# A change to a kernel

A Trainium2 kernel in Tile for eight cores. Each change is traced through the code before it is run; then its result is given, and at the end why.

## The inputs

From the reference program:

~~~python
kernel_name = 'mk_seq_postln_d2_jaxref_r8_2ad373'
~~~

The reference program's inputs, by name, type and shape, before any split over the cores:

~~~text
L0_attn_x: bfloat16 [1, 1024, 256]
L0_attn_Wq: bfloat16 [16, 256, 16]
L0_attn_bq: bfloat16 [16, 16]
L0_attn_Wk: bfloat16 [16, 256, 16]
L0_attn_bk: bfloat16 [16, 16]
L0_attn_Wv: bfloat16 [16, 256, 16]
L0_attn_bv: bfloat16 [16, 16]
L0_attn_Wo: bfloat16 [256, 256]
L0_attn_bo: bfloat16 [256]
L0_ffn_w_router: bfloat16 [8, 256]
L0_ffn_wg: bfloat16 [8, 128, 256]
L0_ffn_wu: bfloat16 [8, 128, 256]
L0_ffn_wd: bfloat16 [8, 256, 128]
L0_ffn_sw_gate: bfloat16 [512, 256]
L0_ffn_sw_up: bfloat16 [512, 256]
L0_ffn_sw_down: bfloat16 [256, 512]
L0_ffn_gate_w: bfloat16 [1, 256]
L1_attn_wq: bfloat16 [256, 256]
L1_attn_wk: bfloat16 [256, 256]
L1_attn_wv: bfloat16 [256, 256]
L1_attn_wo: bfloat16 [256, 256]
L1_ffn_Wg: bfloat16 [256, 4]
L1_ffn_bg: bfloat16 [4]
L1_ffn_W1: bfloat16 [4, 256, 1024]
L1_ffn_W2: bfloat16 [4, 1024, 256]
~~~

## The kernel

This version passes the check below.

~~~python
import numpy as np
import concourse.bass as bass
from concourse import mybir
F32 = mybir.dt.float32
F16 = mybir.dt.float16
BF16 = mybir.dt.bfloat16
I32 = mybir.dt.int32
AF = mybir.ActivationFunctionType
OP = mybir.AluOpType
AX = mybir.AxisListType
CORES = ("core_a", "core_b", "hbm")
GROUPS = [list(range(8))]
SAFE_SQ = 3600.0
def input_shard_spec():
    spec = {}
    for n in ("L0_attn_Wq", "L0_attn_Wk", "L0_attn_Wv"):
        spec[n] = (CORES, None, None)
    for n in ("L0_attn_bq", "L0_attn_bk", "L0_attn_bv"):
        spec[n] = (CORES, None)
    return spec
def _rope_tables():
    inv = 1.0 / 10000.0 ** (np.arange(0, 16, 2, dtype=np.float32) / 16)
    ang = np.arange(1024, dtype=np.float32)[:, None] * inv[None]
    cos = np.ones((16, 1024), dtype=np.float32)
    sin = np.zeros((16, 1024), dtype=np.float32)
    cos[:8], sin[:8] = np.cos(ang).T, np.sin(ang).T
    rope = np.stack([np.tile(cos, (8, 1)), np.tile(sin, (8, 1))], axis=1)
    rope = rope.reshape(128, 2, 8, 128).transpose(2, 0, 1, 3)
    return np.ascontiguousarray(rope.reshape(8 * 128, 256))
class Banks:
    def __init__(self, pool, turn):
        self.pool, self.turn, self.made = pool, turn, 0
    def tile(self, shape, dtype, tag=None, name=None, at=None):
        if at is None:
            at = {"acc": 4, "acc2": 5}.get(tag)
        if at is None:
            at = self.turn[0]
            self.turn = self.turn[1:] + self.turn[:1]
        self.made += 1
        return self.pool.tile(shape, dtype, tag=f"{name}{tag}{self.made}", name=f"{name}_{self.made}", offset=2048 * at)
def kernel(tc, ins, outs):
    nc = tc.nc
    out = outs[0]
    V, A, G, PE, SP = nc.vector, nc.scalar, nc.gpsimd, nc.tensor, nc.sync
    rope_d = nc.inline_tensor(_rope_tables(), name="rope_tables")
    PSUM = bass.MemoryType.PSUM
    with (
        tc.tile_pool(name="consts", bufs=1) as cp,
        tc.tile_pool(name="work", bufs=1) as wp,
        tc.tile_pool(name="pt", bufs=5) as ptp,
        tc.tile_pool(name="ps", bufs=1, space=PSUM) as psp,
        tc.manual_schedule(engines={mybir.EngineType.PE, mybir.EngineType.Activation, mybir.EngineType.DVE, mybir.EngineType.SP, mybir.EngineType.Pool}),
    ):
        ps_big, ps_s, ps_acc, ps_m = Banks(psp, [0, 3]), Banks(psp, [0, 2]), Banks(psp, []), Banks(psp, [7])
        T = SP.dma_start_transpose
        xT = wp.tile([128, 2, 1024], BF16, name="xT")
        raw = {n: cp.tile([128, 2, 2, 16], BF16, name="raw_" + n) for n in ("Wq", "Wk", "Wv")}
        wqk = cp.tile([128, 2, 8, 16], BF16, name="wqk")
        bvb = cp.tile([128, 32], BF16, name="bvb")
        brow = cp.tile([128, 128], BF16, name="brow")
        def load_raw(n):
            SP.dma_start(out=raw[n][:].rearrange("p h k d -> p (h k) d"), in_=ins["L0_attn_" + n].rearrange("h (k p) d -> p (h k) d", p=128))
        load_raw("Wq")
        load_raw("Wk")
        T(xT[:, :, 0:512], ins["L0_attn_x"][0, 0:512, :])
        scratch = cp.tile([128, 512], BF16, name="scratch")
        V.memset(brow[:], 0.0)
        V.memset(scratch[:], 0.0)
        V.memset(wqk[:], 0.0)
        bcols = brow[0:1, :].rearrange("o (j h d) -> o j h d", j=2, h=2)
        G.dma_start(out=bcols[:, 0, :, 0:16], in_=ins["L0_attn_bq"][:, :].rearrange("(o h) d -> o h d", o=1))
        G.dma_start(out=bcols[:, 1, :, 0:16], in_=ins["L0_attn_bk"][:, :].rearrange("(o h) d -> o h d", o=1))
        T(xT[:, :, 512:1024], ins["L0_attn_x"][0, 512:1024, :])
        load_raw("Wv")
        SP.dma_start(out=bvb[:], in_=ins["L0_attn_bv"][:, :].rearrange("h d -> (h d)").rearrange("(o f) -> o f", o=1).to_broadcast([128, 32]))
        ones_c = cp.tile([128, 1], BF16, name="ones_c")
        V.memset(ones_c[:], 1.0)
        warm = cp.tile([128, 1], F32, name="warm")
        A.activation(warm[:], scratch[:, 0:1], AF.Exp)
        qbd0 = cp.tile([128, 2, 1024], F16, name="qbd0")
        kT = cp.tile([128, 1024], F16, name="kT")
        V.memset(kT[:], 0.0)
        V.memset(qbd0[:], 0.0)
        idb = cp.tile([128, 128], BF16, name="idb")
        G.memset(idb[:], 1.0)
        G.affine_select(out=idb[:], in_=idb[:], pattern=[[-1, 128]], base=0, channel_multiplier=1, compare_op=OP.is_equal, fill=0.0)
        v0 = wp.tile([128, 8, 2, 17], F16, name="v0")
        G.memset(v0[:], 1.0)
        tri = cp.tile([128, 128], BF16, name="tri")
        G.memset(tri[:], 1.0)
        G.affine_select(out=tri[:], in_=tri[:], pattern=[[1, 128]], base=0, channel_multiplier=-1, compare_op=OP.is_ge, fill=0.0)
        idh = cp.tile([128, 128], F16, name="idh")
        G.tensor_copy(idh[:], idb[:])
        hm = cp.tile([128, 8, 128], F16, name="hm")
        G.memset(hm[:], 1.0)
        G.affine_select(out=hm[:], in_=hm[:], pattern=[[-16, 8], [0, 128]], base=0, channel_multiplier=1, compare_op=OP.is_ge, fill=0.0)
        G.affine_select(out=hm[:], in_=hm[:], pattern=[[16, 8], [0, 128]], base=15, channel_multiplier=-1, compare_op=OP.is_ge, fill=0.0)
        hmask = hm[:, :, 0]
        ones_r = cp.tile([1, 128], BF16, name="ones_r")
        G.memset(ones_r[:], 1.0)
        mhalf = cp.tile([128, 1], F32, name="mhalf")
        G.memset(mhalf[:], -0.5)
        idf = cp.tile([128, 128], F32, name="idf")
        G.tensor_copy(idf[:], idb[:])
        spare = []
        def pe_warm(n, cols, at=None):
            if at is not None:
                spare[:] = [ps_s.tile([128, 512], F32, name="pwarm", at=at)]
            for _ in range(n):
                PE.matmul(spare[0][:, 0:cols], lhsT=scratch[:, 0:128], rhs=scratch[:, 0:cols], start=True, stop=True)
        pe_warm(7, 512, at=0)
        wgT = cp.tile([128, 2, 8, 128], BF16, name="wgT")
        wuT = cp.tile([128, 2, 8, 128], BF16, name="wuT")
        sgT = cp.tile([128, 2, 4, 128], BF16, name="sgT")
        suT = cp.tile([128, 2, 4, 128], BF16, name="suT")
        wdT = cp.tile([128, 8, 2, 128], BF16, name="wdT")
        sdT = cp.tile([128, 4, 2, 128], BF16, name="sdT")
        T(sgT[:].rearrange("p k b i -> p k (b i)"), ins["L0_ffn_sw_gate"][:, :])
        T(suT[:].rearrange("p k b i -> p k (b i)"), ins["L0_ffn_sw_up"][:, :])
        l1n, l1T = {}, {}
        def l1_transpose(n, copy, where=(ps_m, "m")):
            l1T[n] = cp.tile([128, 2, 256], BF16, name=n + "T")
            transpose_blocks([l1n[n][:, b, k * 128:(k + 1) * 128] for k in range(2) for b in range(2)], l1T[n][:].rearrange("p k (b i) -> p (k b) i", b=2), copy, where)
        wgr = cp.tile([128, 2, 8], BF16, name="wgr")
        G.memset(wgr[:], 0.0)
        late = lambda: SP.dma_start(out=wgr[:, :, 0:4], in_=ins["L1_ffn_Wg"].rearrange("(k p) e -> p k e", p=128))
        bg = cp.tile([1, 8], BF16, name="bg")
        G.memset(bg[:], -3.0e38)
        late2 = lambda: SP.dma_start(out=bg[:, 0:4], in_=ins["L1_ffn_bg"][:].rearrange("(o f) -> o f", o=1))
        st6 = wp.tile([128, 9], F32, name="st6")
        G.memset(st6[:], 0.0)
        G.memset(st6[:, 8:9], 256 * 1e-5)
        msk = wp.tile([128, 9], F32, name="msk")
        G.memset(msk[:, 8:9], 0.5)
        v1 = wp.tile([128, 2, 136], F16, name="v1")
        G.memset(v1[:], 1.0)
        w1 = cp.tile([128, 4, 2, 1024], BF16, name="w1")
        w2 = cp.tile([128, 4, 8, 256], BF16, name="w2")
        def transpose_blocks(blocks, dst, copy, where=(ps_m, "m")):
            ps = where[0].tile([128, len(blocks), 128], BF16, tag=where[1], name="tp")
            for i, b in enumerate(blocks):
                PE.transpose(ps[:, i, :], b, idb[:])
            copy(dst, ps[:])
        def vcopy(o, i):
            V.tensor_copy(o, i)
        def acopy(o, i):
            A.copy(o, i)
        def normalize(acc, dst, n):
            r = wp.tile([128, n], F32, name="rden", bufs=2)
            V.reciprocal(r[:], acc[:, :, 16])
            V.tensor_tensor(dst, acc[:, :, 0:16], r[:].unsqueeze(2).to_broadcast([128, n, 16]), op=OP.mult)
        def peaks(nq, nk, n, at):
            pn = ps_m.tile([16, 2, 128], F32, name="pn", at=at)
            PE.matmul(pn[0:n, 0, :], lhsT=nq, rhs=idb[:], start=True, stop=True)
            PE.matmul(pn[0:n, 1, :], lhsT=nk, rhs=idb[:], start=True, stop=True)
            return pn
        def exceeds(pn, n, name, at):
            mx = wp.tile([16, 2], F32, name=name + "_mx")
            V.tensor_reduce(mx[0:n], pn[0:n], axis=AX.X, op=OP.max)
            if n == 1:
                fl = wp.tile([1, 1], I32, name=name)
                V.tensor_scalar(fl[:], mx[0:1, 0:1], mx[0:1, 1:2], 16.0 * SAFE_SQ, op0=OP.mult, op1=OP.is_gt)
                return fl
            big = wp.tile([16, 1], BF16, name=name + "_big")
            V.tensor_scalar(big[0:n], mx[0:n, 0:1], mx[0:n, 1:2], 16.0 * SAFE_SQ, op0=OP.mult, op1=OP.is_gt)
            pc = ps_m.tile([1, 1], F32, name="pcnt", at=at)
            PE.matmul(pc[:], lhsT=big[0:n], rhs=ones_c[0:n, :], start=True, stop=True)
            fl = wp.tile([1, 1], I32, name=name)
            V.tensor_scalar(fl[:], pc[:], 0.5, None, op0=OP.is_gt)
            return fl
        def exact_head(ps, scores, values, dst, mask):
            scores(ps)
            s = wp.tile([128, 1024], F32, name="x_s")
            if mask is None:
                V.tensor_copy(s[:], ps[:])
            else:
                V.tensor_tensor(s[:], ps[:], mask, op=OP.add)
            m = wp.tile([128, 1], F32, name="x_m")
            V.tensor_reduce(m[:], s[:], axis=AX.X, op=OP.max)
            V.tensor_scalar(m[:], m[:], -0.25, None, op0=OP.mult)
            p = wp.tile([128, 8, 128], BF16, name="x_p")
            A.activation(p[:].rearrange("p a b -> p (a b)"), s[:], AF.Exp, bias=m[:], scale=0.25)
            pT = wp.tile([128, 8, 128], BF16, name="x_pT")
            transpose_blocks([p[:, i, :] for i in range(8)], pT[:], vcopy)
            a = ps_m.tile([128, 1, 17], F32, tag="m", name="x_a")
            for i in range(8):
                PE.matmul(a[:, 0, :], lhsT=pT[:, i, :], rhs=values(i), start=i == 0, stop=i == 7)
            normalize(a[:], dst.unsqueeze(1), 1)
        bqk = cp.tile([128, 1], F32, name="bqk")
        def qk(c0, n, at):
            pq = ps_m.tile([128, n], F32, name="pq", at=at)
            for k in range(2):
                PE.matmul(pq[:], lhsT=wqk[:, k].rearrange("p j d -> p (j d)"), rhs=xT[:, k, c0:c0 + n], start=k == 0, stop=k == 1)
            return pq
        def values(half):
            pv = ps_m.tile([128, 4, 2, 16], F32, tag="m", name="pv")
            for t in range(4):
                tok = slice(512 * half + 128 * t, 512 * half + 128 * t + 128)
                for k in range(2):
                    PE.matmul(pv[:, t], lhsT=xT[:, k, tok], rhs=raw["Wv"][:, :, k, :], start=k == 0, stop=k == 1)
            V.tensor_tensor(v0[:, 4 * half:4 * half + 4, :, 0:16], pv[:], bvb[:].rearrange("p (h d) -> p h d", h=2).unsqueeze(1).to_broadcast([128, 4, 2, 16]), op=OP.add)
        def put_k(c0, ps):
            V.tensor_scalar(kT[0:64, c0:c0 + ps.shape[1]], ps[64:128, :], bqk[64:128, :], None, op0=OP.add)
        def put_q(h, c0, ps, eng):
            r = slice(32 * h, 32 * h + 32)
            dst, src = qbd0[r, h, c0:c0 + ps.shape[1]], ps[r, :]
            if eng is A:
                A.activation(dst, src, AF.Identity, bias=bqk[r, :])
            else:
                V.tensor_scalar(dst, src, bqk[r, :], None, op0=OP.add)
        segs = [
            [(0, 0, 4)], [(1, 1, 3), (3, 3, 1)], [(2, 2, 2), (4, 4, 2)], [(0, 4, 2), (1, 4, 2)], [(5, 5, 3), (7, 7, 1)],
            [(4, 6, 2), (6, 6, 2)], [(0, 6, 2), (1, 6, 2)], [(2, 4, 4)], [(3, 4, 4)],
        ]
        chunks = [(i, h) for i in range(9) for h in range(2)]
        units = [chunks[a:b] for a, b in zip((0, 2, 4, 7, 10, 13, 15, 17), (2, 4, 7, 10, 13, 15, 17, 18))]
        acc0 = []
        left = [20, 52]
        fresh = [True, True]
        sts, pts = {}, {}
        def scores0(u):
            sts[u] = st = ps_big.tile([128, len(units[u]), 512], F32, name="st")
            for p, (i, h) in enumerate(units[u]):
                off = 0
                for kb, qb, n in segs[i]:
                    PE.matmul(st[:, p, off:off + 128 * n], lhsT=kT[:, 128 * kb:128 * kb + 128], rhs=qbd0[:, h, 128 * qb:128 * (qb + n)], start=True, stop=True)
                    off += 128 * n
        def exps0(u):
            pts[u] = pt = ptp.tile([128, 3, 4, 128], BF16, tag="pt", name="pt")
            n = len(units[u])
            A.activation(pt[:, 0:n].rearrange("p c s q -> p c (s q)"), sts[u][:], AF.Exp, scale=0.25)
            for i in sorted({i for i, _ in units[u]}):
                ps = [p for p, (j, _) in enumerate(units[u]) if j == i]
                slot = 0
                for kb, qb, m in segs[i]:
                    if kb == qb:
                        dst = pt[:, ps[0]:ps[-1] + 1, slot, :]
                        V.tensor_tensor(dst, dst, tri[:].unsqueeze(1).to_broadcast([128, len(ps), 128]), op=OP.mult)
                    slot += m
        def apply0(u):
            todo = []
            for p, (i, h) in enumerate(units[u]):
                slot = 0
                for kb, qb, m in segs[i]:
                    todo += [(kb == qb + j, slot + j, kb, qb + j, p, h) for j in range(m)]
                    slot += m
            for _, sl, kb, qb, p, h in sorted(todo):
                g = qb // 4
                left[g] -= 1
                PE.matmul(
                    acc0[g][:, qb % 4, h, :], lhsT=pts[u][:, p, sl, :], rhs=v0[:, kb, h, :],
                    start=fresh[g], stop=left[g] == 0, skip_group_check=True,
                )
                fresh[g] = False
        def norm0(g):
            normalize(acc0[g][:].rearrange("p q h d -> p (q h) d"), y_mine[:, 4 * g:4 * g + 4].rearrange("p q (h d) -> p (q h) d", h=2), 8)
        wrT = wp.tile([128, 2, 9], BF16, name="wrT")
        y_mine = wp.tile([128, 8, 32], F16, name="y_mine")
        sq = wp.tile([128, 3, 1024], BF16, name="sq")
        srcs = (qbd0[:, 0, :], qbd0[:, 1, :], kT[:])
        def square(half):
            for i in range(2):
                sl = slice(512 * half, 512 * half + 512)
                G.tensor_tensor(sq[:, i, sl], srcs[i][:, sl], srcs[i][:, sl], op=OP.mult)
        V.tensor_copy(wqk[:, :, 0:4:2, :].rearrange("p k h d -> p h k d"), raw["Wq"][:])
        V.tensor_copy(wqk[:, :, 4:8:2, :].rearrange("p k h d -> p h k d"), raw["Wk"][:])
        pb = ps_m.tile([128, 1], F32, name="pb", at=4)
        PE.matmul(pb[:], lhsT=brow[:], rhs=ones_c[:], start=True, stop=True)
        V.tensor_copy(bqk[:], pb[:])
        pqa, pqb, pqc, pqd = qk(0, 256, 6), qk(256, 256, 7), qk(512, 256, 2), qk(768, 256, 5)
        put_k(0, pqa[:])
        put_q(0, 256, pqb[:], A)
        put_q(0, 0, pqa[:], V)
        put_q(1, 256, pqb[:], A)
        put_q(1, 0, pqa[:], V)
        A.activation(kT[0:64, 256:512], pqb[64:128, :], AF.Identity, bias=bqk[64:128, :])
        scores0(0)
        for c0, ps in ((512, pqc), (768, pqd)):
            put_k(c0, ps[:])
            put_q(0, c0, ps[:], V)
            put_q(1, c0, ps[:], V)
        acc0.append(ps_acc.tile([128, 4, 2, 17], F32, name="acc0", at=6))
        wo0 = cp.tile([128, 2, 256], BF16, name="wo0")
        bo = cp.tile([1, 256], BF16, name="bo")
        router_n = cp.tile([9, 256], BF16, name="router_n")
        exps0(0)
        scores0(1)
        square(0)
        values(0)
        exps0(1)
        A.dma_start(out=wo0[:], in_=ins["L0_attn_Wo"].rearrange("(k p) n -> p k n", p=128))
        T(wgT[:].rearrange("p k e i -> p k (e i)"), ins["L0_ffn_wg"].rearrange("e i h -> (e i) h"))
        T(wuT[:].rearrange("p k e i -> p k (e i)"), ins["L0_ffn_wu"].rearrange("e i h -> (e i) h"))
        for n in ("wk", "wq", "wv", "wo"):
            l1n[n] = cp.tile([128, 2, 256], BF16, name=n + "_n")
        def load_l1(n):
            SP.dma_start(out=l1n[n][:], in_=ins["L1_attn_" + n].rearrange("(b p) c -> p b c", p=128))
        load_l1("wk")
        load_l1("wq")
        load_l1("wv")
        load_l1("wo")
        pid = SP.partition_id()
        x_own = cp.tile([128, 256], BF16, name="x_own")
        SP.dma_start(out=x_own[:], in_=ins["L0_attn_x"][0, bass.ds(pid * 128, 128), :])
        rope = cp.tile([128, 2, 128], F32, name="rope")
        SP.dma_start(out=router_n[0:8, :], in_=ins["L0_ffn_w_router"][:, :])
        SP.dma_start(out=router_n[8:9, :], in_=ins["L0_ffn_gate_w"][:, :])
        scores0(2)
        exps0(2)
        def norms0(ts):
            for t in ts:
                tok = slice(128 * t, 128 * t + 128)
                for h in range(2):
                    PE.matmul(pn0[:, t, h:h + 1], lhsT=sq[:, h, tok], rhs=ones_c[:], start=True, stop=True)
                PE.matmul(pn0[:, t, 2:4], lhsT=sq[:, 2, tok], rhs=hm[:, 0:4:2, 0], start=True, stop=True)
        square(1)
        G.remote_dma_hostgen_rebase()
        scores0(3)
        values(1)
        V.tensor_tensor(sq[:, 2, :], kT[:], kT[:], op=OP.mult)
        exps0(3)
        A.dma_start(out=bo[:], in_=ins["L0_attn_bo"][:].rearrange("(o f) -> o f", o=1))
        apply0(0)
        scores0(4)
        exps0(4)
        apply0(1)
        acc0.append(ps_acc.tile([128, 4, 2, 17], F32, name="acc0", at=7))
        apply0(2)
        pn0 = ps_m.tile([128, 8, 4], F32, name="pn0", at=5)
        ps_m.turn = [6]
        scores0(5)
        exps0(5)
        norms0(range(0, 8))
        nqk = wp.tile([128, 2], BF16, name="nqk")
        V.tensor_reduce(nqk[:], pn0[:].rearrange("p t (j h) -> p j t h", h=2), axis=AX.XY, op=OP.max)
        norm0(0)
        apply0(3)
        scores0(6)
        exps0(6)
        pn = peaks(nqk[:, 0:1], nqk[:, 1:2], 1, 5)
        apply0(4)
        scores0(7)
        exps0(7)
        flag0 = exceeds(pn, 1, "flag0", 5)
        y_all = wp.tile([128, 8, 32], F16, name="y_all")
        with tc.collective(replica_groups=GROUPS, shared_outs=[y_all[:]], sems=1) as cc:
            (recv,) = cc.sems
            apply0(5)
            apply0(6)
            apply0(7)
            pe_warm(3, 128, at=3)
            redo0 = nc.values_load(flag0[:], min_val=0, max_val=1)
            ps_m.turn = [4]
            with tc.If(redo0 == 1):
                ahead = wp.tile([128, 1024], F32, name="ahead")
                G.iota(ahead[:], pattern=[[1, 1024]], base=0, channel_multiplier=-1, allow_small_or_imprecise_dtypes=True)
                first = wp.tile([128, 8], F32, name="first")
                G.iota(first[:], pattern=[[128, 8]], base=0, channel_multiplier=0, allow_small_or_imprecise_dtypes=True)
                hide = wp.tile([128, 1024], F32, name="hide")
                ps = ps_s.tile([128, 1024], F32, name="x_ps", at=0)
                V.memset(acc0[1][:, :, :, 16:17], 1.0)
                for g in range(2):
                    with tc.For_i(4 * g, 4 * g + 4, 1) as qb:
                        V.tensor_scalar(hide[:], ahead[:], first[:, bass.ds(qb, 1)], -1.0e30, op0=OP.is_gt, op1=OP.mult)
                        for h in range(2):
                            def scores(ps, h=h):
                                for c in range(2):
                                    PE.matmul(ps[:, 512 * c:512 * c + 512], lhsT=qbd0[:, h, bass.ds(qb * 128, 128)], rhs=kT[:, 512 * c:512 * c + 512], start=True, stop=True)
                            if g:
                                dst = acc0[1][:].rearrange("p q h d -> p (q h d)")[:, bass.ds(qb * 34 + (17 * h - 136), 16)]
                            else:
                                dst = y_mine[:].rearrange("p q f -> p (q f)")[:, bass.ds(qb * 32 + 16 * h, 16)]
                            exact_head(ps, scores, lambda i, h=h: v0[:, i, h, :], dst, hide[:])
            ps_m.turn = [7, 6]
            norm0(1)
            po = ps_s.tile([128, 256], F32, name="po", at=2)
            PE.matmul(po[:], lhsT=ones_r[:], rhs=bo[:], start=True, stop=False)
            l1_transpose("wk", acopy)
            ps_m.turn = [6, 7]
            pe_warm(5, 128)
            A.activation(warm[:], mhalf[:], AF.Silu)
            inc = cc.remote_dma_broadcast_einops(y_all[:], y_mine[:], remote_sem=recv, rearrange="R p S f -> S p R f")
            cc.wait_inc(recv, inc, acquire=[y_all[:]])
        pe_warm(1, 128)
        T(sdT[:].rearrange("p b j i -> p b (j i)"), ins["L0_ffn_sw_down"][:, :])
        T(wdT[:].rearrange("p e j i -> p (e j i)").unsqueeze(1), ins["L0_ffn_wd"].rearrange("e h i -> (e h) i"))
        SP.dma_start(out=rope[:], in_=rope_d[bass.ds(pid * 128, 128), :].rearrange("p (a t) -> p a t", a=2))
        late()
        late2()
        G.tensor_copy(w1[0:1, :, 0, 0:1], y_all[0:1, 0:1, 0:1].to_broadcast([1, 4, 1]))
        for e in range(4):
            SP.dma_start(out=w1[:, e], in_=ins["L1_ffn_W1"][e].rearrange("(k p) h -> p k h", p=128))
        def load_w2(e):
            SP.dma_start(out=w2[:, e], in_=ins["L1_ffn_W2"][e].rearrange("(b p) d -> p b d", p=128))
        def rotate(n):
            t = wp.tile([128, 2, 16, 16], BF16, name=n + "R")
            src = l1T[n][:].rearrange("p k (h d) -> p k h d", d=16)
            G.memset(t[:], 0.0)
            for k in range(2):
                G.tensor_scalar(t[:, k, :, 0:4], src[:, k, :, 4:8], -1.0, None, op0=OP.mult)
                G.tensor_copy(t[:, k, :, 4:8], src[:, k, :, 0:4])
            l1T[n + "r"] = t[:].rearrange("p k h d -> p k (h d)")
        def to_T(src16, name):
            ps = ps_m.tile([128, 2, 128], F16, tag="m", name="xps")
            for k in range(2):
                PE.transpose(ps[:, k, :], src16[:, k * 128:(k + 1) * 128], idh[:])
            t = wp.tile([128, 2, 128], F16, name=name)
            V.tensor_copy(t[:], ps[:])
            return t
        def layer_norm(r, name, full=True):
            mv = wp.tile([128, 2], F32, name="mv")
            V.bn_stats(st6[:, 0:6], r)
            V.bn_aggr(mv[:], st6[:])
            rstd = wp.tile([128, 1], F32, name="rstd")
            G.tensor_tensor(rstd[:], mv[:, 1:2], mhalf[:], op=OP.pow)
            hi = wp.tile([128, 256], F16 if full else BF16, name=name + "h")
            V.tensor_scalar(hi[:], r, mv[:, 0:1], rstd[:], op0=OP.subtract, op1=OP.mult)
            if not full:
                return hi
            nmr = wp.tile([128, 1], F32, name="nmr")
            V.tensor_scalar(nmr[:], mv[:, 0:1], rstd[:], -1.0, op0=OP.mult, op1=OP.mult)
            xT = to_T(hi[:], name + "T")
            x32 = wp.tile([128, 256], F32, name=name)
            A.activation(x32[:], r, AF.Identity, bias=nmr[:], scale=rstd[:])
            lo = wp.tile([128, 256], F16, name=name + "l")
            V.tensor_tensor(lo[:], x32[:], hi[:], op=OP.subtract)
            return hi, x32, lo, xT
        y0T = to_T(y_all[:].rearrange("p r f -> p (r f)"), "y0T")
        PE.matmul(po[:], lhsT=idb[:], rhs=x_own[:], start=False, stop=False)
        pe_warm(3, 128)
        for k in range(2):
            PE.matmul(po[:], lhsT=y0T[:, k, :], rhs=wo0[:, k, :], start=False, stop=k == 1)
        psr = ps_acc.tile([128, 2, 10], BF16, tag="acc2", name="psr")
        for k in range(2):
            PE.transpose(psr[:, k, 0:9], router_n[:, k * 128:(k + 1) * 128], idb[0:9, 0:9])
        A.copy(wrT[:], psr[:, :, 0:9])
        l1_transpose("wq", acopy)
        l1_transpose("wv", acopy)
        l1_transpose("wo", acopy, (ps_acc, "acc"))
        pe_warm(6, 128)
        x1h, x1, x1l, x1T = layer_norm(po[:], "x1")
        rotate("wk")
        rotate("wq")
        pgs = []
        def gate_up(c):
            for _ in gate_up_parts(c):
                pass
        def gate_up_parts(c):
            if c == 2:
                pgs.append((ps_acc.tile([128, 4, 128], F32, tag="acc", name="pgg"), ps_s.tile([128, 4, 128], F32, tag="s", name="pgu")))
            else:
                pg = ps_s.tile([128, 2, 4, 128], F32, tag="s", name="pg")
                pgs.append((pg[:, 0], pg[:, 1]))
            gT, uT = (sgT, suT) if c == 0 else (wgT[:, :, 4 * c - 4:4 * c], wuT[:, :, 4 * c - 4:4 * c])
            for pg, wT in zip(pgs[c], (gT, uT)):
                for e in range(4):
                    for k in range(2):
                        PE.matmul(pg[:, e, :], lhsT=wT[:, k, e, :], rhs=x1T[:, k, :], start=k == 0, stop=k == 1)
                yield
        sils, hus = [], []
        def silu(c):
            sil = wp.tile([128, 4, 128], F32, name="sil", bufs=3)
            sils.append(sil)
            A.activation(sil[:], pgs[c][0][:] if c == 2 else pgs[c][0], AF.Silu)
        def up(c):
            hu = wp.tile([128, 4, 128], F16, name="hu", bufs=3)
            hus.append(hu)
            V.tensor_tensor(hu[:], pgs[c][1][:] if c == 2 else pgs[c][1], sils[c][:], op=OP.mult)
        def silu_up(c):
            silu(c)
            up(c)
        pcs, hcs = [], []
        def spread(c):
            pc = ps_m.tile([128, 4, 128], F32, tag="m", name="pc")
            pcs.append(pc)
            for e in range(4 if c else 1):
                col = 4 * c - 4 + e if c else 8
                PE.matmul(pc[:, e, :], lhsT=comb[:, col:col + 1].to_broadcast([128, 128]), rhs=idh[:], start=True, stop=True)
        def combine(c):
            hc = wp.tile([128, 4, 128], F16, name="hc", bufs=3)
            hcs.append(hc)
            if c == 0:
                sh = wp.tile([128, 1, 128], F16, name="sh")
                A.copy(sh[:], pcs[0][:, 0:1, :])
                G.tensor_tensor(hc[:], hus[0][:], sh[:].to_broadcast([128, 4, 128]), op=OP.mult)
            elif c == 1:
                V.tensor_tensor(hc[:], hus[c][:], pcs[c][:], op=OP.mult)
            else:
                sc = wp.tile([128, 4, 128], F16, name="sc", bufs=2)
                A.copy(sc[:], pcs[c][:])
                V.tensor_tensor(hc[:], hus[c][:], sc[:], op=OP.mult)
        def down(c):
            dT = wdT[:, 4 * c - 4:4 * c] if c else sdT
            for e in range(4):
                PE.matmul(acc_f[:], lhsT=hcs[c][:, e, :], rhs=dT[:, e].rearrange("p j i -> p (j i)"), start=False, stop=c == 2 and e == 3)
        acc_f = ps_acc.tile([128, 256], F32, tag="acc2", name="acc_f")
        parts = gate_up_parts(0)
        next(parts)
        x1lT = to_T(x1l[:], "x1lT")
        next(parts)
        lg = ps_m.tile([128, 9], F32, tag="m", name="lg")
        for i, (xt, k) in enumerate(((x1T, 0), (x1T, 1), (x1lT, 0), (x1lT, 1))):
            PE.matmul(lg[:], lhsT=xt[:, k, :], rhs=wrT[:, k, :], start=i == 0, stop=i == 3)
        top = wp.tile([128, 8], F32, name="top")
        V.max(top[:], lg[:, 0:8])
        nm = wp.tile([128, 1], F32, name="nm")
        V.tensor_scalar(nm[:], top[:, 0:1], top[:, 1:2], -0.5, op0=OP.add, op1=OP.mult)
        V.tensor_scalar(msk[:, 0:8], lg[:, 0:8], top[:, 1:2], 0.5, op0=OP.is_ge, op1=OP.mult)
        gate_up(1)
        silu_up(0)
        th = wp.tile([128, 9], F32, name="th")
        A.activation(th[:, 0:8], lg[:, 0:8], AF.Tanh, bias=nm[:])
        A.activation(th[:, 8:9], lg[:, 8:9], AF.Tanh, scale=0.5)
        comb = wp.tile([128, 9], F16, name="comb")
        V.scalar_tensor_tensor(comb[:], th[:], 1.0, msk[:], op0=OP.add, op1=OP.mult)
        parts = gate_up_parts(2)
        next(parts)
        spread(0)
        spread(1)
        next(parts)
        silu_up(1)
        silu(2)
        combine(0)
        combine(1)
        up(2)
        PE.matmul(acc_f[:], lhsT=idh[:], rhs=x1h[:], start=True, stop=False)
        PE.matmul(acc_f[:], lhsT=idh[:], rhs=x1l[:], start=False, stop=False)
        spread(2)
        combine(2)
        down(1)
        down(0)
        A.activation(warm[:], sils[-1][:, 0, 0:1], AF.Exp)
        down(2)
        pe_warm(20, 128, at=0)
        x2h, x2, x2l, x2T = layer_norm(acc_f[:], "x2")
        def rope_T(n, dst, g):
            pa = ps_m.tile([128, 2, 128], F32, tag="m", name="pa")
            for j, w in enumerate((l1T[n][:], l1T[n + "r"])):
                for k in range(2):
                    PE.matmul(pa[:, j, :], lhsT=w[:, k, 128 * g:128 * g + 128], rhs=x2T[:, k, :], start=k == 0, stop=k == 1)
            t1 = wp.tile([128, 2, 128], F32, name="rt1", bufs=2)
            V.tensor_tensor(t1[:], pa[:], rope[:], op=OP.mult)
            V.tensor_tensor(dst, t1[:, 0, :], t1[:, 1, :], op=OP.add)
        kR = wp.tile([128, 2, 128], F16, name="kR")
        qR = wp.tile([128, 2, 128], F16, name="qR")
        sq1 = wp.tile([128, 2, 2, 128], BF16, name="sq1")
        k_all = wp.tile([128, 2, 8, 128], F16, name="k_all")
        v_all = wp.tile([128, 2, 8, 136], F16, name="v_all")
        qbd = wp.tile([128, 2, 8, 128], F16, name="qbd")
        rope_T("wk", kR[:, 0, :], 0)
        pvv = ps_s.tile([128, 256], F32, name="pvv", at=4)
        for k in range(2):
            PE.matmul(pvv[:], lhsT=x2T[:, k, :], rhs=l1T["wv"][:, k, :], start=k == 0, stop=k == 1)
        for g in range(2):
            A.copy(v1[:, g, :].rearrange("p (h d) -> p h d", h=8)[:, :, 0:16], pvv[:, 128 * g:128 * g + 128].rearrange("p (h d) -> p h d", h=8))
        kn_own = wp.tile([128, 16], F16, name="kn_own")
        kn_all = wp.tile([128, 8, 16], F16, name="kn_all")
        def add_norms(j, src):
            pkn = ps_m.tile([128, 2, 8], F32, tag="m", name="pkn")
            V.tensor_tensor(sq1[:, j], src[:], src[:], op=OP.mult)
            for g in range(2):
                PE.matmul(pkn[:, g, :], lhsT=sq1[:, j, g, :], rhs=hmask, start=True, stop=True)
            return pkn[:].rearrange("p g h -> p (g h)")
        def q_side(g):
            rope_T("wq", qR[:, g, :], g)
            V.tensor_tensor(qbd[:, g], qR[:, g:g + 1, :].to_broadcast([128, 8, 128]), hm[:], op=OP.mult)
        q_side(0)
        rope_T("wk", kR[:, 1, :], 1)
        with tc.collective(replica_groups=GROUPS, shared_outs=[k_all[:], v_all[:]], sems=4) as cc:
            s = cc.sems
            incs = []
            for g in range(2):
                incs.append(cc.remote_dma_broadcast_einops(k_all[:, g], kR[:, g, :], remote_sem=s[2 * g], repeat="R p f -> S p R f"))
                incs.append(cc.remote_dma_broadcast_einops(v_all[:, g], v1[:, g, :], remote_sem=s[2 * g + 1], repeat="R p f -> S p R f"))
            for g in range(2):
                cc.wait_inc(s[2 * g], incs[2 * g], acquire=[k_all[:, g]])
                cc.wait_inc(s[2 * g + 1], incs[2 * g + 1], acquire=[v_all[:, g]])
        pe_warm(10, 128)
        qn = wp.tile([128, 16], BF16, name="qn")
        y1 = wp.tile([128, 256], F16, name="y1")
        acc1 = [ps_acc.tile([128, 8, 17], F32, name="acc1", at=6)]
        ps_m.turn = [7]
        ps_big.turn = [0, 3]
        kn = wp.tile([128, 16], BF16, name="kn")
        pt1 = {}
        cuts = [0, 1] + list(range(3, 31, 3)) + [32]
        def scores1(u):
            cs = range(cuts[u], cuts[u + 1])
            st = ps_big.tile([128, len(cs), 512], F32, name="st1")
            pt1[u] = ptp.tile([128, 3, 4, 128], BF16, tag="pt", name="pt1")
            for p, c in enumerate(cs):
                g, kb, q = c // 16, c % 16 // 2, c % 2
                PE.matmul(
                    st[:, p, :], lhsT=k_all[:, g, kb, :],
                    rhs=qbd[:, g, 4 * q:4 * q + 4, :].rearrange("p h q -> p (h q)"), start=True, stop=True,
                )
            A.activation(pt1[u][:, 0:len(cs)].rearrange("p c h q -> p c (h q)"), st[:], AF.Exp, scale=0.25)
        def apply1(u):
            for p, c in enumerate(range(cuts[u], cuts[u + 1])):
                g, kb, q = c // 16, c % 16 // 2, c % 2
                for j in range(4):
                    h = 4 * q + j
                    PE.matmul(
                        acc1[g][:, h, :], lhsT=pt1[u][:, p, j, :], rhs=v_all[:, g, kb, 17 * h:17 * h + 17],
                        start=c % 16 == 0 and j == 0, stop=c % 16 == 15 and j == 3, skip_group_check=True,
                    )
                if c == 15:
                    acc1.append(ps_acc.tile([128, 8, 17], F32, name="acc1", at=7))
                if c == 15:
                    normalize(acc1[g][:], y1[:, 0:128].rearrange("p (h d) -> p h d", h=8), 8)
        def half_T(src, dst, k):
            ps = ps_m.tile([128, 128], F16, tag="m", name="hps")
            PE.transpose(ps[:], src[:, k * 128:(k + 1) * 128], idh[:])
            V.tensor_copy(dst[:, k, :], ps[:])
        def project(po, h, l, yT, k):
            if k == 0:
                PE.matmul(po[:], lhsT=idh[:], rhs=h[:], start=True, stop=False)
                PE.matmul(po[:], lhsT=idh[:], rhs=l[:], start=False, stop=False)
            PE.matmul(po[:], lhsT=yT[:, k, :], rhs=l1T["wo"][:, k, :], start=False, stop=k == 1)
        scores1(0)
        scores1(1)
        V.tensor_scalar(kn_own[:], add_norms(0, kR), 60000.0, None, op0=OP.min)
        with tc.collective(replica_groups=GROUPS, shared_outs=[kn_all[:]], sems=1) as cc:
            (recv,) = cc.sems
            inc = cc.remote_dma_broadcast_einops(kn_all[:], kn_own[:], remote_sem=recv, repeat="R p f -> S p R f")
            cc.wait_inc(recv, inc, acquire=[kn_all[:]])
        G.tensor_copy(w2[0:1, :, 0, 0:1], kn_all[0:1, 0:1, 0:1].to_broadcast([1, 4, 1]))
        load_w2(0)
        load_w2(1)
        load_w2(2)
        load_w2(3)
        n_units = len(cuts) - 1
        for u in range(n_units):
            if u + 2 < n_units:
                scores1(u + 2)
            if u == n_units - 1:
                pe_warm(2, 128, at=2)
            apply1(u)
            if u == 1:
                q_side(1)
            if u == 3:
                V.tensor_copy(qn[:], add_norms(1, qR))
            if u == 6:
                V.tensor_reduce(kn[:], kn_all[:].rearrange("p r h -> p h r"), axis=AX.X, op=OP.max)
                ps_m.turn = [6]
            if u == 7:
                y1T = wp.tile([128, 2, 128], F16, name="y1T")
                half_T(y1, y1T, 0)
            if u == 8:
                pn1 = peaks(qn[:], kn[:], 16, 6)
            if u == 9:
                flag1 = exceeds(pn1, 16, "flag1", 6)
            if u == 10:
                redo1 = nc.values_load(flag1[:], min_val=0, max_val=1)
            if u == 10:
                po1 = ps_acc.tile([128, 256], F32, name="po1", at=6)
                project(po1, x2h, x2l, y1T, 0)
        ps_m.turn = [5]
        with tc.If(redo1 == 1):
            V.memset(acc1[1][:, :, 16:17], 1.0)
            ps = ps_s.tile([128, 1024], F32, name="x_ps", at=0)
            with tc.For_i(0, 8, 1) as h:
                for g in range(2):
                    def scores(ps, g=g):
                        for c in range(2):
                            PE.matmul(ps[:, 512 * c:512 * c + 512], lhsT=qbd[:, g].rearrange("p h q -> p (h q)")[:, bass.ds(h * 128, 128)], rhs=k_all[:, g, 4 * c:4 * c + 4, :].rearrange("p r t -> p (r t)"), start=True, stop=True)
                    dst = acc1[1][:].rearrange("p h d -> p (h d)")[:, bass.ds(h * 17, 16)] if g else y1[:, bass.ds(h * 16, 16)]
                    exact_head(ps, scores, lambda i, g=g: v_all[:, g, i, bass.ds(h * 17, 17)], dst, None)
            half_T(y1, y1T, 0)
            PE.matmul(po1[:], lhsT=idh[:], rhs=x2h[:], start=False, stop=True)
            project(po1, x2h, x2l, y1T, 0)
        normalize(acc1[1][:], y1[:, 128:256].rearrange("p (h d) -> p h d", h=8), 8)
        ps_m.turn = [7]
        pe_warm(3, 128)
        half_T(y1, y1T, 1)
        pe_warm(4, 128)
        project(po1, x2h, x2l, y1T, 1)
        A.activation(warm[:], mhalf[:], AF.Gelu)
        pe_warm(28, 128)
        ps_m.turn = [7, 6]
        x3h, x3, x3l, x3T = layer_norm(po1[:], "x3")
        acc_y = {}
        phs, h1s = {}, {}
        def expert_in_parts(e):
            ph = ps_s.tile([128, 8, 128], F32, tag="s", name="ph")
            for b in range(8):
                for k in range(2):
                    PE.matmul(ph[:, b, :], lhsT=w1[:, e, k, 128 * b:128 * b + 128], rhs=x3T[:, k, :], start=k == 0, stop=k == 1)
                if b == 3:
                    yield
            h1s[e] = wp.tile([128, 8, 128], F16, name="h1", bufs=2)
            A.activation(h1s[e][:], ph[:], AF.Gelu)
        def expert_in(e):
            for _ in expert_in_parts(e):
                pass
        ys = wp.tile([128, 4, 256], F16, name="ys")
        def expert_out(e):
            acc_y[e] = ps_acc.tile([128, 256], F32, tag=("acc", "acc2")[e % 2], name="acc_y")
            for b in range(8):
                PE.matmul(acc_y[e][:], lhsT=h1s[e][:, b, :], rhs=w2[:, e, b, :], start=b == 0, stop=b == 7)
        expert_in(0)
        x3lT = to_T(x3l[:], "x3lT")
        parts = expert_in_parts(1)
        next(parts)
        lg1 = ps_m.tile([128, 8], F32, tag="m", name="lg1")
        for i, (xt, k) in enumerate(((x3T, 0), (x3T, 1), (x3lT, 0), (x3lT, 1))):
            PE.matmul(lg1[:], lhsT=xt[:, k, :], rhs=wgr[:, k, :], start=i == 0, stop=False)
        PE.matmul(lg1[:], lhsT=ones_r[:], rhs=bg[:], start=False, stop=True)
        next(parts, None)
        top1 = wp.tile([128, 8], F32, name="top1")
        V.max(top1[:], lg1[:])
        nm1 = wp.tile([128, 1], F32, name="nm1")
        V.tensor_scalar(nm1[:], top1[:, 0:1], top1[:, 1:2], -0.5, op0=OP.add, op1=OP.mult)
        pen = wp.tile([128, 4], F32, name="pen")
        V.tensor_scalar(pen[:], lg1[:, 0:4], top1[:, 1:2], -1.0e30, op0=OP.is_lt, op1=OP.mult)
        key = wp.tile([128, 4], F32, name="key")
        V.scalar_tensor_tensor(key[:], lg1[:, 0:4], nm1[:], pen[:], op0=OP.add, op1=OP.add)
        key_all = wp.tile([128, 8, 4], F32, name="key_all")
        with tc.collective(replica_groups=GROUPS, shared_outs=[key_all[:]], sems=1) as cc:
            (recv,) = cc.sems
            inc = cc.remote_dma_broadcast_einops(key_all[:], key[:], remote_sem=recv, repeat="R p f -> S p R f")
            cc.wait_inc(recv, inc, acquire=[key_all[:]])
        kb_src = wp.tile([128, 4, 128], F32, name="kb_src")
        V.tensor_copy(kb_src[:], key[:].unsqueeze(2).to_broadcast([128, 4, 128]))
        th1 = wp.tile([128, 4], F32, name="th1")
        A.activation(th1[:], lg1[:, 0:4], AF.Tanh, bias=nm1[:])
        asg = wp.tile([128, 4], F32, name="asg")
        V.tensor_scalar(asg[:], lg1[:, 0:4], top1[:, 1:2], 0.5, op0=OP.is_ge, op1=OP.mult)
        pa = wp.tile([128, 4], F32, name="pa_w")
        V.scalar_tensor_tensor(pa[:], th1[:], 1.0, asg[:], op0=OP.add, op1=OP.mult)
        expert_out(0)
        pkb = ps_m.tile([128, 4, 128], F32, tag="m", name="pkb")
        for e in range(4):
            PE.transpose(pkb[:, e, :], kb_src[:, e, :], idf[:])
        own = wp.tile([128, 4, 128], F32, name="own")
        A.copy(own[:], pkb[:])
        expert_in(2)
        A.copy(ys[:, 0, :], acc_y[0][:])
        expert_out(1)
        expert_in(3)
        A.copy(ys[:, 1, :], acc_y[1][:])
        expert_out(2)
        A.copy(ys[:, 2, :], acc_y[2][:])
        cmp = wp.tile([128, 8, 4, 128], BF16, name="cmp")
        cnt = ps_m.tile([128, 4], F32, tag="m", name="cnt")
        dk = wp.tile([128, 3, 4, 128], BF16, name="dk")
        def keys(r, n):
            return key_all[:, r:r + n, :].unsqueeze(3).to_broadcast([128, n, 4, 128]), own[:].unsqueeze(1).to_broadcast([128, n, 4, 128])
        G.tensor_tensor(dk[:, 0:2], *keys(5, 2), op=OP.subtract)
        G.tensor_tensor(dk[:, 2:3], *keys(7, 1), op=OP.subtract)
        for r, n in ((0, 2), (2, 2), (4, 1)):
            V.tensor_tensor(cmp[:, r:r + n], *keys(r, n), op=OP.is_gt)
        V.tensor_scalar(cmp[:, 5:8], dk[:], 0.0, None, op0=OP.is_gt)
        def count(rs):
            for r in rs:
                for e in range(4):
                    PE.matmul(cnt[:, e:e + 1], lhsT=cmp[:, r, e, :], rhs=ones_c[:], start=r == 0 and e == 0, stop=r == 7 and e == 3, skip_group_check=True)
        count(range(0, 4))
        pr = ps_s.tile([128, 256], F32, tag="s", name="pr")
        count(range(4, 8))
        expert_out(3)
        gate = wp.tile([128, 4], F32, name="gate")
        V.scalar_tensor_tensor(gate[:], cnt[:], 255.5, pa[:], op0=OP.is_lt, op1=OP.mult)
        dg = wp.tile([128, 4, 128], F16, name="dg")
        for e in range(4):
            V.tensor_scalar(dg[:, e, :], idh[:], gate[:, e:e + 1], None, op0=OP.mult)
        A.copy(ys[:, 3, :], acc_y[3][:])
        for e in range(3):
            PE.matmul(pr[:], lhsT=dg[:, e, :], rhs=ys[:, e, :], start=e == 0, stop=False)
        PE.matmul(pr[:], lhsT=idh[:], rhs=x3h[:], start=False, stop=False)
        PE.matmul(pr[:], lhsT=idh[:], rhs=x3l[:], start=False, stop=False)
        PE.matmul(pr[:], lhsT=dg[:, 3, :], rhs=ys[:, 3, :], start=False, stop=True)
        fin = layer_norm(pr[:], "fin", False)
        fin_all = wp.tile([128, 8, 256], BF16, name="fin_all")
        parts = [slice(0, 16), slice(16, 48), slice(48, 88), slice(88, 128)]
        with tc.collective(replica_groups=GROUPS, shared_outs=[fin_all[:]], sems=4) as cc:
            incs = [cc.remote_dma_broadcast_einops(fin_all[h], fin[h], remote_sem=sem, repeat="R p f -> S p R f") for h, sem in zip(parts, cc.sems)]
            for h, sem, inc in zip(parts, cc.sems, incs):
                cc.wait_inc(sem, inc, acquire=[fin_all[h]])
        for h, queue in zip(parts, (SP, A, SP, A)):
            queue.dma_start(out=out[0].rearrange("(r p) f -> p r f", p=128)[h], in_=fin_all[h])
~~~

## The check

Each version is built for the chip and then run in the instruction-level simulator with its race detector on. The run must end, and the outputs must be finite and agree with the reference within bounds. A version can fail by a data race, a semaphore race, a deadlock, NaN or inf, wrong values, a read of memory that it has not written, or a refusal by the build. The simulator fills memory that was never written with NaN and refuses most reads of bytes that still belong to an earlier tile. Tile gives a tile its slot at its first write; tiles of one tag take their slots in the order in which the code first writes them, while other ready work may be reordered; a deadlock over slots is found when the kernel is built.

## Change 1, to the kernel above

~~~diff
--- before.py
+++ after.py
@@ -346,11 +346,13 @@
         with tc.collective(replica_groups=GROUPS, shared_outs=[y_all[:]], sems=1) as cc:
             (recv,) = cc.sems
             apply0(5)
+            pe_warm(2, 128, at=2)
             apply0(6)
+            pe_warm(3, 128)
             apply0(7)
-            pe_warm(3, 128, at=3)
+            pe_warm(2, 128)
             redo0 = nc.values_load(flag0[:], min_val=0, max_val=1)
-            ps_m.turn = [4]
+            ps_m.turn = [5]
             with tc.If(redo0 == 1):
                 ahead = wp.tile([128, 1024], F32, name="ahead")
                 G.iota(ahead[:], pattern=[[1, 1024]], base=0, channel_multiplier=-1, allow_small_or_imprecise_dtypes=True)
@@ -373,7 +375,7 @@
                             exact_head(ps, scores, lambda i, h=h: v0[:, i, h, :], dst, hide[:])
             ps_m.turn = [7, 6]
             norm0(1)
-            po = ps_s.tile([128, 256], F32, name="po", at=2)
+            po = ps_s.tile([128, 256], F32, name="po", at=3)
             PE.matmul(po[:], lhsT=ones_r[:], rhs=bo[:], start=True, stop=False)
             l1_transpose("wk", acopy)
             ps_m.turn = [6, 7]
~~~

### Trace

1. Hunks in order.
 - Warm-ups: `pe_warm(2, 128, at=2)` after `apply0(5)`, `pe_warm(3, 128)` after `apply0(6)`, and `pe_warm(2, 128)` after `apply0(7)` replacing `pe_warm(3, 128, at=3)`. The `pwarm` tile moves from PSUM bank 3 to bank 2 and starts earlier.
 - `ps_m.turn = [4]` becomes `[5]`: the redo block's `tp` and `x_a` move from bank 4 to bank 5.
 - `po` moves from `at=2` to `at=3`.
 No semaphore, SBUF tile or DRAM access changes.

2. Who holds bank 2 when the new `pwarm` is first written? `units` cut at 0, 2, 4, 7, 10, 13, 15, 17, 18, so sizes are 2, 2, 3, 3, 3, 2, 2, 1. `ps_big` alternates 0 and 3, so `st` occupies: u0 banks 0-1, u1 3-4, u2 0-2, u3 3-5, u4 0-2, u5 3-4, u6 0-1, u7 bank 3. Bank 2 was last in u4, read by `exps0(4)`. That is written well before the collective, and `scores0(6)` already had to wait for the same release at banks 0-1. u6 is 2 × 2048 bytes and stops short of bank 2. The new matmul therefore waits only on an earlier Activation instruction; no cycle follows.

3. Do the interleaved warm-ups disturb open accumulations? `acc0[0]` is in bank 6 and `acc0[1]` in bank 7. `acc0[1]` runs through `apply0(5)`, `apply0(6)` and `apply0(7)` with one start (`fresh[g]`) and one stop (`left[g] == 0`). The warm-up uses `start=True`; the Trainium skill's PSUM page limits that clear to the 2 KiB bank of the output and the quadrants it writes. Bank 2 is not 6 or 7, so the bits of `acc0[1]` remain set and the next apply still adds.

4. Are the warm operands legal and written? `scratch` is zeroed by `V.memset(scratch[:], 0.0)`, 128 columns are within one bank, and `spare[0]` is rebound by the `at=2` call before the two calls without `at`. Those write the same tile from TensorE in order. Closed.

5. How long does `spare[0]` live? It serves `pe_warm(5, 128)`, `pe_warm(1, 128)`, `pe_warm(3, 128)` and `pe_warm(6, 128)`, until `pe_warm(20, 128, at=0)` rebinds it. Which tiles touch bank 2 meanwhile? `x_ps` is [128, 1024] fp32 at 0, banks 0-1 only. `ps_m` uses 5, then 7 and 6; `psr` is bank 5; the `wo` transpose is bank 4. Bank 2 is next taken by `pg` of `gate_up(1)`, banks 2-3, after `pe_warm(6, 128)`. No tile needs bank 2 while the spare still has later writes, so no slot deadlock.

6. Bank 3 for `po`: previous holder is u7's `st`, read by `exps0(7)`; `apply0(7)` already consumes that result, and the tile release covers the bank. The group opens with `ones_r`/`bo`, `start=True`, then adds `x_own` and two `wo0` products. Between them come `wk` transposes in 7 or 6, warm matmuls in bank 2, and `y0T` in 6 or 7. Does any `start=True` hit bank 3? None in that span; the later `pg` of c=1 covers bank 3.

7. Does that `pg` overwrite `po` too early? `po` is last read in `layer_norm(po[:], "x1")` by `A.activation(x32[:], r, ...)`. `gate_up(1)` comes later in the text and must wait for the release of both `spare` (bank 2) and `po` (bank 3). Before the change the same two banks were held by the same two tiles, swapped. The Activation read waits on statistics only, not on `pg`. Closed.

8. The redo block on bank 5: previous users are `pqd`, u3's `st`, `pn0` and `pn`. `pn0` is read by the `nqk` reduce, which `pn`'s matmul consumes. `pn` is read by `V.tensor_reduce` in `exceeds`, whose flag feeds `redo0`; with `n == 1` no `pcnt` is made. So bank 5 is quiet before the branch. `tp` is 8 × 128 bf16 = 2048 bytes, one bank. `x_a` follows after `vcopy`, whose output `pT` is its own lhsT, so even TensorE waits for that read. `values(i)` there is `v0` in SBUF. `psr` takes bank 5 only after the block, and `turn` is reset to `[7, 6]`. Other redo tiles sit at 0-1, 6 and 7. No overlap.

9. Weighing. Numerical operands are unchanged, and bank owners are disjoint or ordered by earlier reads. The riskiest new access is `pwarm` in bank 2 between applies, closed by u6 covering only banks 0-1 and `exps0(4)` preceding it. Forecast: the version passes.

Verdict before the run: it passes the check (chance of passing: 95 in 100).

### Result

The version passed the check.

## Why change 1 passed

A near version deadlocked:

~~~text
concourse.bass_interp.DeadlockException: Deadlock detected!
Tile tp_4_687 (needed by I-688, InstMatmult from kernel.py::142) is waiting for a slot of tag 'tpacc4' of pool 'ps' (bufs=1); live tiles on the bytes of that tag's free slots: pwarm_2_430.
If tiles on the same bytes must be live at the same time, give one of them other bytes, for example with offset= or a larger ring window.
Core 0, ins I-689, InstMatmult from kernel.py::142 deadlocked waiting for instruction I-688, InstMatmult from kernel.py::142 to start in instruction I-689
Core 0, ins I-690, InstMatmult from kernel.py::142 deadlocked waiting for instruction I-688, InstMatmult from kernel.py::142 to start in instruction I-690
[cut]
~~~

From that version to this one:

~~~diff
--- before.py
+++ after.py
@@ -347,5 +347,5 @@
             (recv,) = cc.sems
             apply0(5)
-            pe_warm(2, 128, at=4)
+            pe_warm(2, 128, at=2)
             apply0(6)
             pe_warm(3, 128)
@@ -376,5 +376,5 @@
             ps_m.turn = [7, 6]
             norm0(1)
-            po = ps_s.tile([128, 256], F32, name="po", at=2)
+            po = ps_s.tile([128, 256], F32, name="po", at=3)
             PE.matmul(po[:], lhsT=ones_r[:], rhs=bo[:], start=True, stop=False)
             l1_transpose("wk", acopy)
~~~

The weak place is the lifetime of the second `pwarm` tile. After `pe_warm(2, 128, at=2)`, `spare[0]` keeps that tile through `pe_warm(5, 128)`, `pe_warm(1, 128)`, `pe_warm(3, 128)` and `pe_warm(6, 128)`. Its bank must be free of other first writes until then.

The near version used `at=4`. `l1_transpose("wo", acopy, (ps_acc, "acc"))` places its `tp` in bank 4, because `Banks` maps `"acc"` to 4, and PE reaches it before `pe_warm(6, 128)`. That tile waits for `pwarm`, whose last writes stand behind it on PE. The message says so: `tp_4_687`, tag `tpacc4`, blocked by live `pwarm_2_430`, with the following PE instructions stuck behind I-688.

`at=2` avoids this. Bank 2's earlier holder, the three-bank `st` of unit 4, is read by `exps0(4)`. Its next taker, the `pg` of `gate_up(1)` in banks 2-3, follows `pe_warm(6, 128)`. Moving `po` out of bank 2 is needed with it: `po` in bank 2 would wait for `pwarm` while `pe_warm(5, 128)` stood behind it (not run).

The deciding rule is in the message: tiles on the same bytes cannot be live together. The printed PE order makes it a cycle.

On a chip. No chip run of this version is shown, and a pass in the simulator leaves that open.

The trace in hindsight. The forecast was right. Step 5 decided it: it lists the later warm-ups and finds that bank 2 has no other taker before `pe_warm(6, 128)` ends. It also places the `wo` transpose in bank 4, the one that hung the near version. Step 7 closes the other half, the release of `po` before `pg`.

Step 8 is false in "Other redo tiles sit at 0-1, 6 and 7": the redo block uses `x_ps` in 0-1 and `acc0[1]` in 7, and for `g == 0` it writes `y_mine` in SBUF, so bank 6 is not touched.

The pass settles the slot-cycle doubts of steps 2, 5 and 7 for the build. No step rested on left-out lines.

To carry over. When a PSUM scratch tile is moved and reused by later calls without `at`, follow it to its last write and check that no other tile on that bank is first written on the same engine before then.
